# Reordering of the window-attention phase across TensorE, ScalarE and VectorE, with half-group score hand-off and a new PSUM home for the transposed maxima

A Trainium2 kernel in raw Bass, reviewed for correctness before it was run.

## The reference

~~~python
import numpy as np
import jax
import jax.numpy as jnp
def _softmax(x, axis=-1):
    return jax.nn.softmax(x, axis=axis)
def _gelu(x):
    return jax.nn.gelu(x, approximate=True)
def _silu(x):
    return jax.nn.silu(x)
def _sigmoid(x):
    return jax.nn.sigmoid(x)
def _layernorm(x, axis=-1, eps=1e-05):
    m = jnp.mean(x, axis=axis, keepdims=True)
    v = jnp.var(x, axis=axis, keepdims=True)
    return (x - m) / jnp.sqrt(v + eps)
def _scatter_add(tgt, idx, src, axis=0):
    return tgt.at[idx].add(src)
def _segment_sum(src, seg, n):
    return jax.ops.segment_sum(src, seg, n)
kernel_name = 'mk_conv_preact_d2_conv_nchw256_r2_c597e8'
def setup_inputs(seed: int=0):
    np.random.seed(seed)
    _w = jnp.asarray
    def _rec_inputs():
        import jax
        import jax.numpy as jnp
        _gk = jax.random.key(seed)
        x = -8.268e-05 + 0.9999 * jax.random.normal(jax.random.fold_in(_gk, 1), (4, 128, 112, 112), jnp.float32)
        return x
    x = _rec_inputs()
    def _L0_conv_setup():
        import jax, jax.numpy as jnp
        import numpy as np
        WIN = 8
        HEADS = 8
        LN_EPS = 1e-05
        key = jax.random.key(seed)
        ks = jax.random.split(key, 4)
        B, C, H, W = (4, 128, 112, 112)
        x = jax.random.normal(ks[0], (B, C, H, W), jnp.float32)
        ln_gamma = jnp.ones((C,), jnp.float32)
        ln_beta = jnp.zeros((C,), jnp.float32)
        s_in = float(np.sqrt(6.0 / (C + 3 * C)))
        w_qkv = jax.random.uniform(ks[1], (3 * C, C), jnp.float32, -s_in, s_in)
        b_qkv = jnp.zeros((3 * C,), jnp.float32)
        s_out = float(np.sqrt(6.0 / (C + C)))
        w_out = jax.random.uniform(ks[2], (C, C), jnp.float32, -s_out, s_out)
        b_out = jnp.zeros((C,), jnp.float32)
        return {'x': x, 'ln_gamma': ln_gamma, 'ln_beta': ln_beta, 'w_qkv': w_qkv, 'b_qkv': b_qkv, 'w_out': w_out, 'b_out': b_out}
    _L0_conv_all = _L0_conv_setup()
    _L0_conv_in = {k: v for k, v in _L0_conv_all.items() if k in ('ln_gamma', 'ln_beta', 'w_qkv', 'b_qkv', 'w_out', 'b_out')}
    del _L0_conv_all
    def _L1_conv_setup():
        import jax, jax.numpy as jnp
        import numpy as np
        B, C, H, W = (8, 128, 32, 32)
        NH = 8
        CM = 1024
        EPS = 1e-05
        def _repbn(x, g, b, m, v, alpha):
            bn = (x - m) * jax.lax.rsqrt(v + EPS) * g + b
            return bn + alpha * x
        key = jax.random.key(seed)
        ks = jax.random.split(key, 16)
        n = lambda k, s: jax.random.normal(k, s, dtype=jnp.float32) * 0.02
        return {'x': jax.random.normal(ks[0], (B, C, H, W), dtype=jnp.float32), 'Wqkv': n(ks[1], (C, 3 * C)), 'bqkv': n(ks[2], (3 * C,)), 'dw_w': n(ks[3], (C, 1, 3, 3)), 'dw_b': n(ks[4], (C,)), 'Wproj': n(ks[5], (C, C)), 'bproj': n(ks[6], (C,)), 'bn1_g': jnp.ones((C,), jnp.float32), 'bn1_b': jnp.zeros((C,), jnp.float32), 'bn1_m': n(ks[7], (C,)), 'bn1_v': jax.random.uniform(ks[8], (C,), dtype=jnp.float32) + 0.5, 'alpha1': jnp.ones((1,), jnp.float32), 'Wfc1': n(ks[9], (C, CM)), 'bfc1': n(ks[10], (CM,)), 'Wfc2': n(ks[11], (CM, C)), 'bfc2': n(ks[12], (C,)), 'bn2_g': jnp.ones((C,), jnp.float32), 'bn2_b': jnp.zeros((C,), jnp.float32), 'bn2_m': n(ks[13], (C,)), 'bn2_v': jax.random.uniform(ks[14], (C,), dtype=jnp.float32) + 0.5, 'alpha2': jnp.ones((1,), jnp.float32)}
    _L1_conv_all = _L1_conv_setup()
    _L1_conv_in = {k: v for k, v in _L1_conv_all.items() if k in ('Wqkv', 'bqkv', 'dw_w', 'dw_b', 'Wproj', 'bproj', 'bn1_g', 'bn1_b', 'bn1_m', 'bn1_v', 'alpha1', 'Wfc1', 'bfc1', 'Wfc2', 'bfc2', 'bn2_g', 'bn2_b', 'bn2_m', 'bn2_v', 'alpha2')}
    del _L1_conv_all
    return {'x': x, 'L0_conv_ln_gamma': _L0_conv_in['ln_gamma'], 'L0_conv_ln_beta': _L0_conv_in['ln_beta'], 'L0_conv_w_qkv': _L0_conv_in['w_qkv'], 'L0_conv_b_qkv': _L0_conv_in['b_qkv'], 'L0_conv_w_out': _L0_conv_in['w_out'], 'L0_conv_b_out': _L0_conv_in['b_out'], 'L1_conv_Wqkv': _L1_conv_in['Wqkv'], 'L1_conv_bqkv': _L1_conv_in['bqkv'], 'L1_conv_dw_w': _L1_conv_in['dw_w'], 'L1_conv_dw_b': _L1_conv_in['dw_b'], 'L1_conv_Wproj': _L1_conv_in['Wproj'], 'L1_conv_bproj': _L1_conv_in['bproj'], 'L1_conv_bn1_g': _L1_conv_in['bn1_g'], 'L1_conv_bn1_b': _L1_conv_in['bn1_b'], 'L1_conv_bn1_m': _L1_conv_in['bn1_m'], 'L1_conv_bn1_v': _L1_conv_in['bn1_v'], 'L1_conv_alpha1': _L1_conv_in['alpha1'], 'L1_conv_Wfc1': _L1_conv_in['Wfc1'], 'L1_conv_bfc1': _L1_conv_in['bfc1'], 'L1_conv_Wfc2': _L1_conv_in['Wfc2'], 'L1_conv_bfc2': _L1_conv_in['bfc2'], 'L1_conv_bn2_g': _L1_conv_in['bn2_g'], 'L1_conv_bn2_b': _L1_conv_in['bn2_b'], 'L1_conv_bn2_m': _L1_conv_in['bn2_m'], 'L1_conv_bn2_v': _L1_conv_in['bn2_v'], 'L1_conv_alpha2': _L1_conv_in['alpha2']}
def reference(x, L0_conv_ln_gamma, L0_conv_ln_beta, L0_conv_w_qkv, L0_conv_b_qkv, L0_conv_w_out, L0_conv_b_out, L1_conv_Wqkv, L1_conv_bqkv, L1_conv_dw_w, L1_conv_dw_b, L1_conv_Wproj, L1_conv_bproj, L1_conv_bn1_g, L1_conv_bn1_b, L1_conv_bn1_m, L1_conv_bn1_v, L1_conv_alpha1, L1_conv_Wfc1, L1_conv_bfc1, L1_conv_Wfc2, L1_conv_bfc2, L1_conv_bn2_g, L1_conv_bn2_b, L1_conv_bn2_m, L1_conv_bn2_v, L1_conv_alpha2):
    import jax
    import jax.numpy as jnp
    def _L0_conv_ref(x, ln_gamma, ln_beta, w_qkv, b_qkv, w_out, b_out):
        import jax, jax.numpy as jnp
        import numpy as np
        WIN = 8
        HEADS = 8
        LN_EPS = 1e-05
        B, C, H, W = x.shape
        w = WIN
        h = HEADS
        d = C // h
        T = w * w
        xb = jnp.transpose(x, (0, 2, 3, 1))
        win = xb.reshape(B, H // w, w, W // w, w, C)
        win = win.transpose(0, 1, 3, 2, 4, 5).reshape(-1, T, C)
        mu = jnp.mean(win, axis=-1, keepdims=True)
        var = jnp.var(win, axis=-1, keepdims=True)
        xn = (win - mu) * jax.lax.rsqrt(var + LN_EPS) * ln_gamma + ln_beta
        qkv = xn @ w_qkv.T + b_qkv
        q, k, v = jnp.split(qkv, 3, axis=-1)
        def to_heads(t):
            return t.reshape(t.shape[0], T, h, d).transpose(0, 2, 1, 3)
        q, k, v = (to_heads(q), to_heads(k), to_heads(v))
        scale = 1.0 / np.sqrt(d)
        scores = jnp.einsum('nhqd,nhkd->nhqk', q * scale, k)
        attn = jax.nn.softmax(scores, axis=-1)
        o = jnp.einsum('nhqk,nhkd->nhqd', attn, v)
        o = o.transpose(0, 2, 1, 3).reshape(-1, T, C)
        o = o @ w_out.T + b_out
        out = o.reshape(B, H // w, W // w, w, w, C)
        out = out.transpose(0, 1, 3, 2, 4, 5).reshape(B, H, W, C)
        return jnp.transpose(out, (0, 3, 1, 2))
    def _L1_conv_ref(x, Wqkv, bqkv, dw_w, dw_b, Wproj, bproj, bn1_g, bn1_b, bn1_m, bn1_v, alpha1, Wfc1, bfc1, Wfc2, bfc2, bn2_g, bn2_b, bn2_m, bn2_v, alpha2):
        import jax, jax.numpy as jnp
        import numpy as np
        B, C, H, W = (8, 128, 32, 32)
        NH = 8
        CM = 1024
        EPS = 1e-05
        def _repbn(x, g, b, m, v, alpha):
            bn = (x - m) * jax.lax.rsqrt(v + EPS) * g + b
            return bn + alpha * x
        b, c, h, w = x.shape
        n = h * w
        hd = c // NH
        scale = hd ** (-0.5)
        t = x.reshape(b, c, n).transpose(0, 2, 1)
        qkv = (t @ Wqkv + bqkv).reshape(b, n, 3, NH, hd).transpose(2, 0, 3, 1, 4)
        q, k, v = (qkv[0], qkv[1], qkv[2])
        q = jax.nn.relu(q) * scale
        k = jax.nn.relu(k)
        ctx = jnp.einsum('bhnd,bhne->bhde', k, v)
        out = jnp.einsum('bhnd,bhde->bhne', q, ctx)
        out = out.transpose(0, 2, 1, 3).reshape(b, n, c)
        img = out.transpose(0, 2, 1).reshape(b, c, h, w)
        img = jax.lax.conv_general_dilated(img, dw_w, (1, 1), 'SAME', feature_group_count=c)
        img = img + dw_b[None, :, None, None]
        out = img.reshape(b, c, n).transpose(0, 2, 1)
        out = out @ Wproj + bproj
        t = _repbn(t + out, bn1_g, bn1_b, bn1_m, bn1_v, alpha1)
        ff = jax.nn.gelu(t @ Wfc1 + bfc1, approximate=False) @ Wfc2 + bfc2
        t = _repbn(t + ff, bn2_g, bn2_b, bn2_m, bn2_v, alpha2)
        return t.transpose(0, 2, 1).reshape(b, c, h, w)
    def _gn(v, G=32, eps=1e-05):
        B_, C_, H_, W_ = v.shape
        g = v.reshape(B_, G, C_ // G, H_, W_)
        m = jnp.mean(g, axis=(2, 3, 4), keepdims=True)
        s = jnp.var(g, axis=(2, 3, 4), keepdims=True)
        return ((g - m) / jnp.sqrt(s + eps)).reshape(v.shape)
    def _ln_c(v, eps=1e-06):
        m = jnp.mean(v, axis=1, keepdims=True)
        s = jnp.var(v, axis=1, keepdims=True)
        return (v - m) / jnp.sqrt(s + eps)
    def _ln_t(v, eps=1e-05):
        m = jnp.mean(v, axis=-1, keepdims=True)
        s = jnp.var(v, axis=-1, keepdims=True)
        return (v - m) / jnp.sqrt(s + eps)
    def _to_tokens(v):
        B_, C_, H_, W_ = v.shape
        return v.reshape(B_, C_, H_ * W_).transpose(0, 2, 1)
    def _from_tokens(t, like):
        B_, C_, H_, W_ = like.shape
        return t.transpose(0, 2, 1).reshape(B_, C_, H_, W_)
    x = x + _L0_conv_ref(_gn(x), L0_conv_ln_gamma, L0_conv_ln_beta, L0_conv_w_qkv, L0_conv_b_qkv, L0_conv_w_out, L0_conv_b_out)
    x = x + _L1_conv_ref(_gn(x), L1_conv_Wqkv, L1_conv_bqkv, L1_conv_dw_w, L1_conv_dw_b, L1_conv_Wproj, L1_conv_bproj, L1_conv_bn1_g, L1_conv_bn1_b, L1_conv_bn1_m, L1_conv_bn1_v, L1_conv_alpha1, L1_conv_Wfc1, L1_conv_bfc1, L1_conv_Wfc2, L1_conv_bfc2, L1_conv_bn2_g, L1_conv_bn2_b, L1_conv_bn2_m, L1_conv_bn2_v, L1_conv_alpha2)
    return x
_drawn_inputs = setup_inputs
def setup_inputs(seed=0):
    import zlib
    import numpy as np
    out = dict(_drawn_inputs(seed))
    spreads = {'L0_conv_ln_gamma': (1.0, 0.6),
     'L0_conv_ln_beta': (0.0, 0.1),
     'L0_conv_b_qkv': (0.0, 0.1),
     'L0_conv_b_out': (0.0, 0.1),
     'L1_conv_bn1_g': (1.0, 0.2),
     'L1_conv_bn1_b': (0.0, 0.1),
     'L1_conv_bn2_g': (1.0, 0.2),
     'L1_conv_bn2_b': (0.0, 0.398)}
    factors = {'L1_conv_dw_b': 8.0,
     'L1_conv_bproj': 3.263,
     'L1_conv_bn1_m': 6.448,
     'L1_conv_bfc1': 8.0,
     'L1_conv_bfc2': 7.736,
     'L1_conv_bn2_m': 8.0}
    for name, (base, spread) in spreads.items():
        noise = np.random.default_rng([zlib.crc32(name.encode()), seed]).standard_normal(out[name].shape)
        drawn = base * np.exp(spread * noise) if base else spread * noise
        out[name] = jnp.asarray(drawn.astype(out[name].dtype))
    for name, factor in factors.items():
        out[name] = (out[name] * factor).astype(out[name].dtype)
    return out
~~~

## The kernel before

This version passed the check below.

Parts that the change does not touch are left out, as marked.

~~~python
from contextlib import ExitStack
import numpy as np
import concourse.bass as bass
from concourse import mybir
F32 = mybir.dt.float32
BF16 = mybir.dt.bfloat16
F32R = mybir.dt.float32r
ALU = mybir.AluOpType
ACT = mybir.ActivationFunctionType
AX = mybir.AxisListType
P = 128
NIMG, C, H, W = 4, 128, 112, 112
HW = H * W
WIN, NH, HD = 8, 8, 16
STRIP_ROWS = WIN
STRIPS = H // STRIP_ROWS
STRIP = STRIP_ROWS * W
GROUP_PAIRS = (4, 3)
GROUP_FIRST = (0, 4)
GROUPS = 2 * STRIPS
QUADS = 4
VCOLS = 2 * (HD + 1)
BLOCK_ROWS = 4
BLOCK = BLOCK_ROWS * W
BLOCKS = H // BLOCK_ROWS
CM = 1024
NF = CM // P
QUADS_D = BLOCKS // 4
SPLIT_J = (0, 1, 2, 4, 5)
NS = len(SPLIT_J)
WHOLE_J = tuple(j for j in range(NF) if j not in SPLIT_J)
FC1_BANKS = 4
FC2_LAG = 4
CTX_LAG = 2
QW = W + 2
RING = 4 * BLOCK_ROWS + 2
KV_TILES = STRIP // P
KV_CHUNKS = ((0, 2), (2, 2), (4, 2), (6, 1))
TAPS = [(dy, dx) for dy in range(3) for dx in range(3)]
NTAP = len(TAPS)
GN_EPS, LN_EPS, BN_EPS = 1e-5, 1e-5, 1e-5
VEC = ["gamma", "beta", "bq", "bk", "bout", "dwb", "bproj", "g1", "b1", "m1", "v1", "a1", "bfc2",
       "g2", "b2", "m2", "v2", "a2", "mask_lo", "mask_hi", "bv", "blq"]
NVEC = len(VEC)
WMATS = ["wq", "wk", "wv", "wout", "lwq", "lwk", "lwv", "wproj"]
CMATS = ["ident", "gmat", "cmask", "bias_lk", "bias_lv"]
def build(nc, x_d, vec_d, fc1b_d, dw_d, wm_d, cm_d, w1_d, w2_d, sel_d, out_d):
    with ExitStack() as ctx:
        def sb(name, shape, dt=F32, stack=ctx):
            return stack.enter_context(nc.sbuf_tensor(name, shape, dt))
        def sem(name):
            return ctx.enter_context(nc.semaphore(name))
# ... lines 53 to 85 left out
        PAR = ["bq_s", "bk_lo", "bk_hi", "s1", "B1", "cb", "s2", "B2", "r1", "r2", "K1", "K2"]
        def par_(name):
            k = PAR.index(name)
            return par[:, k:k + 1]
# ... lines 90 to 137 left out
        bank = [ctx.enter_context(nc.psum_tensor(f"bank{n}", [P, 512], F32)) for n in range(8)]
# ... lines 139 to 223 left out
        NCONST = 8
# ... lines 225 to 231 left out
        def group_loop(eng, i, step, prologue, epilogue):
            prologue(i * GROUPS)
            def strip(s, g0):
                for gg in range(2):
                    def near(k, g=g0 + gg if g0 is not None else None):
                        return g is None or 0 <= g + k < GROUPS
                    step(i * GROUPS + s * 2 + gg, s, gg, near)
# ... lines 239 to 243 left out
        def block_loop(eng, i, step):
            def four(h, b0):
                for u in range(4):
                    def near(k, b=b0 + u if b0 is not None else None):
                        return b is None or 0 <= b + k < BLOCKS
                    step(i * BLOCKS + h * 4 + u, h * 2 + u // 2, h * 4 + u, u, near)
# ... lines 250 to 300 left out
        def _(pool):
            g = nc.gpsimd
            g.memset(neghalf[:], -0.5).then_inc(ones_set, 1)
            g.memset(vx[:], 0.0).then_inc(ones_set, 1)
            g.memset(mx[:], 0.0).then_inc(ones_set, 1)
            g.memset(qbd[:], 0.0).then_inc(ones_set, 1)
            g.memset(oring[:], 0.0).then_inc(ones_set, 1)
            pool.wait_ge(ones_set, 5)
            pool.wait_ge(par_sq, 2)
            g.tensor_tensor(par_("r1"), par_("s1"), neghalf[:, 0:1], ALU.pow).then_inc(par_chain, 1)
            g.tensor_tensor(par_("r2"), par_("s2"), neghalf[:, 0:1], ALU.pow).then_inc(par_chain, 1)
            def gn_coef(n):
                pool.wait_ge(gvar_ready, n + 1)
# ... lines 314 to 319 left out
            def ln_rstd(G, gg):
                n = GROUP_PAIRS[gg]
                pool.wait_ge(lnmv_ready, G + 1)
                hold(pool)
# ... lines 324 to 330 left out
            def residual(G, s, gg):
                pool.wait_ge(ob_ready, G + 1)
                hold(pool)
                xw = windows(s, gg)
                g.tensor_tensor(xw, xw, by_window(ob[:, gg, :], gg), ALU.add).then_inc(x1_ready, 1)
            def step(G, s, gg, near):
                if near(-2):
                    residual(G - 2, s - 1, gg)
                if near(2):
                    ln_rstd(G + 2, gg)
            def epilogue(G0):
                for gg in range(2):
                    residual(G0 + GROUPS - 2 + gg, STRIPS - 1, gg)
            with pool.Fori(0, NIMG) as i:
                gn_coef(i * 2)
# ... lines 346 to 357 left out
                def step_d(B, s, b, u, near):
                    if u == 0 and not near(4):
                        pool.wait_ge(tap_ready, (B + 1) * NTAP)
                        hold(pool)
# ... lines 362 to 370 left out
                block_loop(pool, i, step_d)
        @block.scalar
        def _(act):
            a = nc.scalar
            act.wait_ge(consts_loaded, 16 * NCONST)
            a.activation(w1s[0][:], w1f[:], ACT.Copy)
            for k, j in enumerate(SPLIT_J):
                a.activation(w2s[0][:, k, :], w2[:, j, :], ACT.Copy)
            a.activation(lws[0][:], wm[:, WMATS.index("lwq"):WMATS.index("lwq") + 4, :], ACT.Copy)\
                .then_inc(weights_hi, 1)
            act.wait_ge(par_ready, 1)
            def xn_evac(G, gg):
                n = P * GROUP_PAIRS[gg]
                act.wait_ge(xnt_mm, G + 1)
                a.activation(xn[:, gg, 0:n], bank[5][:, 0:n], ACT.Identity, bias=v("beta"),
                             scale=v("gamma")).then_inc(xn_ready, 1)
            def qk_evac(G, gg):
                n = P * GROUP_PAIRS[gg]
                act.wait_ge(q_mm, G + 1)
                for j in range(QUADS):
                    r = slice(32 * j, 32 * j + 32)
                    m = a.activation(qbd[r, gg, 0:n // 64, j, :],
                                     bank[4][r, 0:n].rearrange("p (w q) -> p w q", q=64), ACT.Identity,
                                     bias=par_("bq_s")[r], scale=float(HD) ** -0.5)
                m.then_inc(q_ready, 1)
                act.wait_ge(k_mm, G + 1)
                kp = bank[5][:, 0:n].rearrange("p (w k) -> p w k", k=64)
                a.activation(kx[:, gg, 0:n // 64, 0, :], kp, ACT.Identity, bias=par_("bk_lo"),
                             scale=v("mask_lo"))
                a.activation(kx[:, gg, 0:n // 64, 1, :], kp, ACT.Identity, bias=par_("bk_hi"),
                             scale=v("mask_hi")).then_inc(k_ready, 1)
            def exps(G, gg):
                for b in range(GROUP_PAIRS[gg]):
                    if b % 2 == 0:
                        act.wait_ge(st_mm, G * 2 + 1 + b // 2)
                    m = a.activation(prob[:, 2 * b:2 * b + 2].rearrange("p w j q -> p (w j q)"), bank[b][:],
                                     ACT.Exp)
                m.then_inc(prob_ready, 1)
            def ot_evac(G, gg):
                n = P * GROUP_PAIRS[gg]
                act.wait_ge(ot_mm, G + 1)
                a.activation(ot[:, gg, 0:n], bank[4][:, 0:n], ACT.Identity, bias=v("bv")).then_inc(ot_ready, 1)
            def ob_evac(G, gg):
                n = P * GROUP_PAIRS[gg]
                act.wait_ge(out_mm, G + 1)
                a.activation(ob[:, gg, 0:n], bank[5][:, 0:n], ACT.Identity, bias=v("bout"))\
                    .then_inc(ob_ready, 1)
            def prologue(G):
                xn_evac(G, 0)
                qk_evac(G, 0)
                xn_evac(G + 1, 1)
            def step(G, s, gg, near):
                if near(-2):
                    act.wait_ge(lnrs_ready, G + 1)
                    ob_evac(G - 2, gg)
                if near(1):
                    qk_evac(G + 1, 1 - gg)
                exps(G, gg)
                if near(2):
                    xn_evac(G + 2, gg)
                if near(-1):
                    ot_evac(G - 1, 1 - gg)
            def epilogue(G0):
                act.wait_ge(x1_ready, G0 + GROUPS - 2)
                ob_evac(G0 + GROUPS - 2, 0)
                ot_evac(G0 + GROUPS - 1, 1)
                ob_evac(G0 + GROUPS - 1, 1)
            with act.Fori(0, NIMG) as i:
                group_loop(act, i, step, prologue, epilogue)
                def high_strip(s, sp):
                    act.wait_ge(tfull_ready, i * STRIPS + s + 1)
                    a.activation(tsth[:, sp, :], tfull[:, sp, :], ACT.Copy).then_inc(tsth_ready, 1)
                def strip_c(s):
                    for cc, (_, n) in enumerate(KV_CHUNKS):
                        K = (i * STRIPS + s) * len(KV_CHUNKS) + cc
                        act.wait_ge(kv_ready, K + 1)
                        a.activation(krel[:, cc, 0:n, :], kv[:, cc, 0:n, 0, :], ACT.Relu)\
                            .then_inc(krel_ready, 1)
                high_strip(0, 0)
                with act.Fori(0, STRIPS // 2 - 1) as h:
                    high_strip(h * 2 + 1, 1)
                    strip_c(h * 2)
# ... lines 453 to 457 left out
                def tb_high(B, bb):
                    act.wait_ge(tf_ready, B + 1)
                    a.activation(tbh[:, bb, :], tf[:, bb, :], ACT.Copy).then_inc(tbh_ready, 1)
                def q_high(B, bb, prev=True, n=4):
                    act.wait_ge(lq_mm, B + 1)
                    if prev:
                        act.wait_ge(ql_ready, B)
                    a.activation(qf[:], bank[n][:, 0:BLOCK], ACT.Relu, bias=v("blq"))
                    a.activation(qh[:, bb, :], bank[n][:, 0:BLOCK], ACT.Relu, bias=v("blq"))\
                        .then_inc(qh_ready, 1)
                def o_read(B, u, prev=True, after=True, n=4):
                    act.wait_ge(o_mm, B + 1)
                    rows = bank[n][:, 0:BLOCK].rearrange("p (r c) -> p r c", c=W)
                    for ring, row in ring_copies(u, prev, after):
                        a.activation(oring[:, ring, 1:W + 1], rows[:, row, :], ACT.Copy)
                    a.activation(oring[:, ring_rows(u), 1:W + 1], rows, ACT.Copy).then_inc(o_ready, 1)
                def dw_high(B):
                    act.wait_ge(tap_ready, (B + 1) * NTAP)
                    a.activation(dwh[:], bank[5][:, 0:BLOCK], ACT.Copy).then_inc(dwh_ready, 1)
                def scaled_x(B, b, bb):
                    a.activation(ub[:, bb, :], ximg[:, bass.ds(b * BLOCK, BLOCK)], ACT.Identity,
                                 bias=gpar[:, 1:2], scale=gpar[:, 0:1]).then_inc(u_ready, 1)
                def t1_high(B, bb):
                    act.wait_ge(t1_ready, B + 1)
                    a.activation(t1h[:, bb, :], t1[:, bb, :], ACT.Copy).then_inc(t1h_ready, 1)
                    a.activation(wb[:, bb, :], t1[:, bb, :], ACT.Identity, bias=par_("K2"),
                                 scale=par_("s2")).then_inc(wb_ready, 1)
                def hidden(B, j):
                    H = B * NF + j
                    act.wait_ge(h_mm, H + 1)
                    if j not in SPLIT_J:
                        a.activation(hw[:, WHOLE_J.index(j), :], bank[j % FC1_BANKS][:, 0:BLOCK], ACT.Gelu,
                                     bias=fc1b[:, j:j + 1]).then_inc(hf_ready, 1)
                        return
                    k = SPLIT_J.index(j)
                    if k >= 2:
                        act.wait_ge(hl_ready, B * NS + k - 1)
                    a.activation(hf[:, k % 2, :], bank[j % FC1_BANKS][:, 0:BLOCK], ACT.Gelu,
                                 bias=fc1b[:, j:j + 1]).then_inc(hf_ready, 1)
                    act.wait_ge(hf_ready, H + 1)
                    a.activation(hh[:, k, :], hf[:, k % 2, :], ACT.Copy).then_inc(hh_ready, 1)
                def step_d(B, s, b, u, near):
# ... lines 500 to 502 left out
                    for j in range(NF):
                        hidden(B, j)
                        if j == 1 and near(4):
                            q_high(B + 4, u % 2)
                        if j == 2 and near(5):
                            tb_high(B + 5, (u + 1) % 2)
                        if j == 5 and near(1):
                            t1_high(B + 1, (u + 1) % 2)
                    if near(4):
                        o_read(B + 4, u, after=near(5))
                B0 = i * BLOCKS
                act.wait_ge(gpar_ready, i + 1)
                tb_high(B0, 0)
                tb_high(B0 + 1, 1)
# ... lines 517 to 530 left out
        def _(dve):
# ... lines 532 to 537 left out
            d.tensor_tensor(par_("bk_hi"), v("bk"), v("mask_hi"), ALU.mult)
            d.tensor_scalar(par_("s1"), v("v1"), BN_EPS, None, ALU.add).then_inc(par_sq, 1)
            d.tensor_scalar(par_("s2"), v("v2"), BN_EPS, None, ALU.add).then_inc(par_sq, 1)
            dve.wait_ge(ones_set, 5)
            for s in range(2):
# ... lines 543 to 546 left out
            d.tensor_tensor(par_("r1"), par_("r1"), v("g1"), ALU.mult)
            d.tensor_tensor(par_("r2"), par_("r2"), v("g2"), ALU.mult).then_inc(par_chain, 1)
            dve.wait_ge(par_chain, 3)
            d.tensor_tensor(par_("B1"), v("m1"), par_("r1"), ALU.mult)
            d.tensor_tensor(par_("B2"), v("m2"), par_("r2"), ALU.mult)
            d.tensor_tensor(par_("s1"), par_("r1"), v("a1"), ALU.add)
            d.tensor_tensor(par_("s2"), par_("r2"), v("a2"), ALU.add).then_inc(par_chain, 1)
            dve.wait_ge(par_chain, 4)
            d.tensor_tensor(par_("B1"), v("b1"), par_("B1"), ALU.subtract)
            d.tensor_tensor(par_("B2"), v("b2"), par_("B2"), ALU.subtract)
            dve.wait_ge(cb_mm, 1)
            d.tensor_tensor(par_("cb"), bank[7][:, 0:1], v("bproj"), ALU.add).then_inc(par_chain, 1)
            dve.wait_ge(par_chain, 5)
            d.scalar_tensor_tensor(par_("K1"), par_("cb"), par_("s1"), par_("B1"), ALU.mult, ALU.add)
            d.scalar_tensor_tensor(par_("K2"), v("bfc2"), par_("s2"), par_("B2"), ALU.mult, ALU.add)\
                .then_inc(par_ready, 1)
            dve.wait_ge(weights_hi, 1)
# ... lines 564 to 585 left out
            def ln_stats(G, gg):
                n = GROUP_PAIRS[gg]
                dve.wait_ge(xt_mm, G + 1)
                for t in range(n):
# ... lines 590 to 596 left out
            def ln_norm(G, gg):
                n = GROUP_PAIRS[gg]
                dve.wait_ge(lnrs_ready, G + 1)
                for t in range(n):
# ... lines 601 to 603 left out
            def v_evac(G, gg):
                n = GROUP_PAIRS[gg]
                dve.wait_ge(v_mm, G + 1)
                for w2 in range(2):
                    for s in range(2):
                        src = bank[4][64 * w2:64 * w2 + 64, 0:P * n]\
                            .rearrange("p (t j s d) -> p t j s d", j=QUADS, s=2, d=HD)[:, :, :, s, :]
                        dst = vx[64 * s:64 * s + 64, gg, w2:2 * n:2, :, (HD + 1) * s:(HD + 1) * s + HD]
                        m = d.tensor_copy(dst, src)
                m.then_inc(v_ready, 1)
            def cast_qk(G, gg):
                n = GROUP_PAIRS[gg]
                dve.wait_ge(q_ready, G + 1)
                d.tensor_copy(q16[:, gg, 0:2 * n], qbd[:, gg, 0:2 * n])
                dve.wait_ge(k_ready, G + 1)
                d.tensor_copy(k16[:, gg, 0:2 * n], kx[:, gg, 0:2 * n]).then_inc(qk16_ready, 1)
            def maxima(G, gg):
                dve.wait_ge(smax_mm, G + 1)
                for b in range(GROUP_PAIRS[gg]):
                    m = d.tensor_reduce(mx[:, gg, 8 * b:8 * b + 8],
                                        bank[b][:].rearrange("p (e k) -> p e k", k=64), AX.X, ALU.max)
                m.then_inc(max_ready, 1)
            def mt_evac(G, gg):
                dve.wait_ge(mt_mm, G + 1)
                d.tensor_copy(mt16[:, gg, :], bank[4][0:32, 0:64].bitcast(BF16)).then_inc(mt_ready, 1)
            def normalise(G, gg, h):
                k = min(2, GROUP_PAIRS[gg] - 2 * h)
                dve.wait_ge(pv_mm, G * 2 + 1 + h)
                src = bank[6 + h][:, 0:k * QUADS * VCOLS].rearrange("p (t e c) -> p t e c", e=8, c=HD + 1)
                d.reciprocal(rden[:, gg, 2 * h:2 * h + k, :], src[:, :, :, HD]).then_inc(rden_ready, 1)
                dve.wait_ge(rden_ready, G * 2 + 1 + h)
                r = rden[:, gg, 2 * h:2 * h + k, :].unsqueeze(3).to_broadcast([P, k, 8, HD])
                dst = oh[:, gg, 2 * P * h:2 * P * h + P * k].rearrange("p (t e c) -> p t e c", e=8, c=HD)
                d.tensor_tensor(dst, src[:, :, :, 0:HD], r, ALU.mult).then_inc(oh_ready, 1)
            def prologue(G):
                gn_apply(G, 0, 0)
                gn_apply(G + 1, 0, 1)
                ln_stats(G, 0)
                ln_norm(G, 0)
                ln_stats(G + 1, 1)
                cast_qk(G, 0)
                ln_norm(G + 1, 1)
                v_evac(G, 0)
            def strip_stats(s, G):
                dve.wait_ge(x1_ready, G)
                for h in range(2):
                    src = ximg[:, bass.ds(s * STRIP + h * BLOCK, BLOCK)]
                    m = d.bn_stats(gstats[:, bass.ds(s * 2 + h, 1), :].rearrange("p a c -> p (a c)"), src)
                return m
            def step(G, s, gg, near):
                if near(2):
                    gn_apply(G + 2, s + 1, gg)
                maxima(G, gg)
                if near(-1):
                    normalise(G - 1, 1 - gg, 0)
                mt_evac(G, gg)
                if near(-1):
                    normalise(G - 1, 1 - gg, 1)
                if near(2):
                    ln_stats(G + 2, gg)
                if near(1):
                    cast_qk(G + 1, 1 - gg)
                if near(2):
                    ln_norm(G + 2, gg)
                if near(1):
                    v_evac(G + 1, 1 - gg)
                if gg == 1 and near(-2):
                    strip_stats(s - 1, G - 1)
            def epilogue(G0):
                normalise(G0 + GROUPS - 1, 1, 0)
                normalise(G0 + GROUPS - 1, 1, 1)
                strip_stats(STRIPS - 1, G0 + GROUPS).then_inc(gst_ready, 1)
            def loaded_stats(s):
                for h in range(2):
                    src = ximg[:, bass.ds(s * STRIP + h * BLOCK, BLOCK)]
                    m = d.bn_stats(gstats[:, bass.ds(s * 2 + h, 1), :].rearrange("p a c -> p (a c)"), src)
# ... lines 680 to 684 left out
            def image(i, next_image):
# ... lines 686 to 691 left out
                hold(dve)
                def norm_strip(s, sp, reuse=True):
                    if reuse:
                        dve.wait_ge(tstl_ready, i * STRIPS + s - 1)
                    d.tensor_scalar(tfull[:, sp, :], ximg[:, bass.ds(s * STRIP, STRIP)], gcoef[:, 0:1],
                                    gcoef[:, 1:2], ALU.mult, ALU.add).then_inc(tfull_ready, 1)
                def strip_c(s):
                    for cc, (_, n) in enumerate(KV_CHUNKS):
                        dve.wait_ge(kv_mm, (i * STRIPS + s) * len(KV_CHUNKS) + cc + 1)
                        src = bank[2 + cc][:, 0:2 * P * n].rearrange("p (t c) -> p t c", c=2 * P)
                        bias = cm[:, CMATS.index("bias_lk"):CMATS.index("bias_lk") + 2, :]\
                            .rearrange("p (a b) c -> p a (b c)", a=1).to_broadcast([P, n, 2 * P])
                        d.tensor_tensor(kv[:, cc, 0:n].rearrange("p t b c -> p t (b c)"), src, bias,
                                        ALU.add).then_inc(kv_ready, 1)
                norm_strip(0, 0, False)
                norm_strip(1, 1, False)
                with dve.Fori(0, STRIPS // 2 - 1) as h:
                    for sp in range(2):
# ... lines 710 to 720 left out
                def q_low(B, bb):
                    dve.wait_ge(qh_ready, B + 1)
                    d.tensor_tensor(ql[:, bb, :], qf[:], qh[:, bb, :].bitcast(F32), ALU.subtract)\
                        .then_inc(ql_ready, 1)
                def taps(B, u, k0, k1, last, first=False):
                    acc = bank[5][:, 0:BLOCK].rearrange("p (r c) -> p r c", c=W)
                    for k in range(k0, k1):
                        dy, dx = TAPS[k]
                        if k == 0:
                            if not first:
                                dve.wait_ge(dwl_ready, B)
                            dve.wait_ge(o_ready, B + 1 if last else B + 2)
                            if last:
                                dve.wait_ge(pad_ready, i + 1)
                        else:
                            dve.wait_ge(tap_ready, B * NTAP + k)
                        src = oring[:, BLOCK_ROWS * u + dy:BLOCK_ROWS * (u + 1) + dy, dx:dx + W]
# ... lines 738 to 751 left out
                def t1_low(B, bb):
                    dve.wait_ge(t1h_ready, B + 1)
                    d.tensor_tensor(t1l[:, bb, :], t1[:, bb, :], t1h[:, bb, :].bitcast(F32),
                                    ALU.subtract).then_inc(t1l_ready, 1)
                def finish(B, s, bb, reuse):
                    if reuse:
                        dve.wait_ge(y_stored[bb], (i * STRIPS + s) * 16)
# ... lines 759 to 766 left out
                def step_d(B, s, b, u, near):
# ... lines 768 to 787 left out
                    if near(2):
                        taps(B + 2, (u + 2) % 4, 7, NTAP, not near(3))
                    if next_image and u % 2 == 1 and near(-4):
                        next_stats(s - 2, u // 2)
                B0 = i * BLOCKS
                d.tensor_scalar(gpar[:, 0:1], gcoef[:, 0:1], par_("s1"), None, ALU.mult)
                d.scalar_tensor_tensor(gpar[:, 1:2], gcoef[:, 1:2], par_("s1"), par_("K1"), ALU.mult,
                                       ALU.add).then_inc(gpar_ready, 1)
                dve.wait_ge(tstl_ready, (i + 1) * STRIPS)
# ... lines 797 to 812 left out
                q_low(B0 + 2, 0)
                taps(B0, 0, 0, NTAP, False, first=True)
                norm_block(B0 + 4, 4, 0)
                tb_low(B0 + 4, 0)
                q_low(B0 + 3, 1)
                dw_low(B0)
                taps(B0 + 1, 1, 0, 4, False)
                mix(B0, 0)
                taps(B0 + 1, 1, 4, NTAP, False)
                t1_low(B0, 0)
                block_loop(dve, i, step_d)
                finish((i + 1) * BLOCKS - 1, STRIPS - 1, 1, True)
                if next_image:
                    next_stats(STRIPS - 2, 0)
                    next_stats(STRIPS - 1, 1).then_inc(gst_ready, 1)
            with dve.Fori(0, NIMG - 1) as i:
                image(i, True)
            image(NIMG - 1, False)
        @block.tensor
        def _(pe):
            mm = nc.tensor.matmul
            tr = nc.tensor.transpose
            pe.wait_ge(consts_loaded, 16 * NCONST)
            pe.wait_ge(consts_cast, 1)
            mm(bank[7][:, 0:1], wmat("wproj"), v("dwb"), start=True, stop=True).then_inc(cb_mm, 1)
            pe.wait_ge(weights_lo, 1)
            def group_norm(n):
                pe.wait_ge(gmv_ready, n + 1)
                mm(bank[7][:, 0:2], cmat("gmat"), mv[:], start=True, stop=True).then_inc(gmean_mm, 1)
                pe.wait_ge(gdev_ready, n + 1)
                mm(bank[7][:, 2:3], cmat("gmat"), gdev[:, 0:1], start=True, stop=True).then_inc(gvar_mm, 1)
            def ln_transpose(G, gg):
                pe.wait_ge(xg_ready, G + 1)
                for t in range(GROUP_PAIRS[gg]):
                    m = tr(bank[5][:, P * t:P * t + P], xg[:, gg, P * t:P * t + P], cmat("ident"))
                m.then_inc(xt_mm, 1)
            def ln_back(G, gg):
                pe.wait_ge(xc_ready, G + 1)
                for t in range(GROUP_PAIRS[gg]):
                    m = tr(bank[5][:, P * t:P * t + P], xc[:, gg, P * t:P * t + P], cmat("ident"))
                m.then_inc(xnt_mm, 1)
            def project_q(G, gg):
                n = P * GROUP_PAIRS[gg]
                pe.wait_ge(xn_ready, G + 1)
                mm(bank[4][:, 0:n], wmat("wq"), xn[:, gg, 0:n], start=True, stop=True).then_inc(q_mm, 1)
            def project_k(G, gg):
                n = P * GROUP_PAIRS[gg]
                mm(bank[5][:, 0:n], wmat("wk"), xn[:, gg, 0:n], start=True, stop=True).then_inc(k_mm, 1)
            def project_v(G, gg):
                for t in range(GROUP_PAIRS[gg]):
                    m = mm(bank[4][:, P * t:P * t + P], xn[:, gg, P * t:P * t + P], wmat("wv"),
                           start=True, stop=True)
                m.then_inc(v_mm, 1)
            def score_rows(G, gg):
                pe.wait_ge(qk16_ready, G + 1)
                for w in range(2 * GROUP_PAIRS[gg]):
                    for jj in range(2):
                        c = 256 * (w % 2) + P * jj
                        m = mm(bank[w // 2][:, c:c + P],
                               q16[:, gg, w, 2 * jj:2 * jj + 2, :].rearrange("p j q -> p (j q)"),
                               k16[:, gg, w, :, :].rearrange("p s k -> p (s k)"), start=True, stop=True)
                m.then_inc(smax_mm, 1)
            def transpose_maxima(G, gg):
                pe.wait_ge(max_ready, G + 1)
                tr(bank[4][0:32, 0:64].bitcast(BF16), mx[:, gg, :], ident16[:]).then_inc(mt_mm, 1)
            def score_cols(G, gg, h):
                for w in range(4 * h, min(4 * h + 4, 2 * GROUP_PAIRS[gg])):
                    c = 256 * (w % 2)
                    for jj in range(2):
                        mm(bank[w // 2][:, c + P * jj:c + P * jj + P], sel16[:, 2 * w + jj, :], mt16[:, gg, :],
                           start=(jj == 0), stop=True, skip_group_check=True)
                    m = mm(bank[w // 2][:, c:c + 256], kx[:, gg, w, :, :].rearrange("p s k -> p (s k)"),
                           qbd[:, gg, w, :, :].rearrange("p j q -> p (j q)"), start=False, stop=True,
                           skip_group_check=True)
                m.then_inc(st_mm, 1)
            def attend(G, gg, h):
                for w in range(4 * h, min(4 * h + 4, 2 * GROUP_PAIRS[gg])):
                    t, w2 = w // 2, w % 2
                    for j in range(QUADS):
                        c = (t % 2) * QUADS * VCOLS + j * VCOLS
                        m = mm(bank[6 + h][64 * w2:64 * w2 + 64, c:c + VCOLS], prob[:, w, j, :],
                               vx[:, gg, w, j, :], start=True, stop=True)
                m.then_inc(pv_mm, 1)
            def out_transpose(G, gg):
                pe.wait_ge(oh_ready, G * 2 + 2)
                for t in range(GROUP_PAIRS[gg]):
                    m = tr(bank[4][:, P * t:P * t + P], oh[:, gg, P * t:P * t + P], cmat("ident"))
                m.then_inc(ot_mm, 1)
            def out_project(G, gg):
                n = P * GROUP_PAIRS[gg]
                pe.wait_ge(ot_ready, G + 1)
                mm(bank[5][:, 0:n], wmat("wout"), ot[:, gg, 0:n], start=True, stop=True).then_inc(out_mm, 1)
            def prologue(G):
                ln_transpose(G, 0)
                ln_back(G, 0)
                project_q(G, 0)
                project_k(G, 0)
                pe.wait_ge(k_ready, G + 1)
                project_v(G, 0)
                ln_transpose(G + 1, 1)
                ln_back(G + 1, 1)
            def step(G, s, gg, near):
                ng = 1 - gg
                if near(-1):
                    pe.wait_ge(prob_ready, G)
                score_rows(G, gg)
                if near(1):
                    pe.wait_ge(xn_ready, G + 2)
                if near(-2):
                    out_project(G - 2, gg)
                if near(1):
                    if not near(-2):
                        pe.wait_ge(v_ready, G + 1)
                    project_q(G + 1, ng)
                    if near(-2):
                        pe.wait_ge(ob_ready, G - 1)
                    project_k(G + 1, ng)
                if near(-1):
                    pe.wait_ge(prob_ready, G)
                    pe.wait_ge(v_ready, G)
                    if near(-2):
                        pe.wait_ge(oh_ready, G * 2 - 2)
                    attend(G - 1, ng, 0)
                if near(1):
                    pe.wait_ge(q_ready, G + 2)
                else:
                    pe.wait_ge(ot_ready, G - 1)
                transpose_maxima(G, gg)
                if near(-1):
                    attend(G - 1, ng, 1)
                if near(2):
                    pe.wait_ge(k_ready, G + 2)
                    ln_transpose(G + 2, gg)
                pe.wait_ge(mt_ready, G + 1)
                score_cols(G, gg, 0)
                if near(1):
                    project_v(G + 1, ng)
                score_cols(G, gg, 1)
                if near(2):
                    ln_back(G + 2, gg)
                if near(-1):
                    if near(1):
                        pe.wait_ge(v_ready, G + 2)
                    out_transpose(G - 1, ng)
            def epilogue(G0):
                G = G0 + GROUPS - 1
                out_project(G - 1, 0)
                pe.wait_ge(prob_ready, G + 1)
                attend(G, 1, 0)
                attend(G, 1, 1)
                out_transpose(G, 1)
                pe.wait_ge(ob_ready, G)
                out_project(G, 1)
            with pe.Fori(0, NIMG) as i:
                group_norm(i * 2)
                group_loop(pe, i, step, prologue, epilogue)
                group_norm(i * 2 + 1)
                pe.wait_ge(ob_ready, (i + 1) * GROUPS)
                def lkv(s, sp, cc):
                    t0, n = KV_CHUNKS[cc]
                    for t in range(n):
                        c = slice(P * (t0 + t), P * (t0 + t) + P)
                        for k, (x, w) in enumerate(((tsth, lws[0]), (tsth, lws[1]), (tstl, lws[0]))):
                            if cc == 0 and t == 0 and k == 2:
                                pe.wait_ge(tstl_ready, i * STRIPS + s + 1)
                            m = mm(bank[2 + cc][:, 2 * P * t:2 * P * t + 2 * P], x[:, sp, c],
                                   w[:, 1:3, :].rearrange("p a b -> p (a b)"), start=(k == 0), stop=(k == 2))
                    m.then_inc(kv_mm, 1)
                def context(K, cc, first=False, last=False):
                    n = KV_CHUNKS[cc][1]
                    pe.wait_ge(krel_ready, K + 1)
                    for t in range(n):
                        m = mm(bank[6][:, 0:P], krel[:, cc, t, :], kv[:, cc, t, 1, :],
                               start=(first and t == 0), stop=(last and t == n - 1), skip_group_check=True)
                    m.then_inc(ctx_mm, 1)
                NK = len(KV_CHUNKS)
                def strip_c(s, sp, first):
                    pe.wait_ge(tsth_ready, i * STRIPS + s + 1)
                    for cc in range(NK):
                        lkv(s, sp, cc)
                        if cc >= CTX_LAG or not first:
                            context((i * STRIPS + s) * NK + cc - CTX_LAG, (cc - CTX_LAG) % NK,
                                    first=(first and cc == CTX_LAG))
                strip_c(0, 0, True)
                strip_c(1, 1, False)
                with pe.Fori(1, STRIPS // 2) as h:
                    for sp in range(2):
                        strip_c(h * 2 + sp, sp, False)
                for cc in range(NK - CTX_LAG, NK):
                    context((i + 1) * (STRIPS * NK) - NK + cc, cc, last=(cc == NK - 1))
                def split_mm(out, w, x, start=True, stop=True):
                    mm(out, w[0], x[0], start=start, stop=False)
                    mm(out, w[1], x[0], start=False, stop=False)
                    return mm(out, w[0], x[1], start=False, stop=stop)
                def lq(B, bb, n=4):
                    pe.wait_ge(tbh_ready, B + 1)
# ... lines 1009 to 1070 left out
_HEAD_ORDER = np.concatenate([np.arange(HD) + HD * (j + 4 * s) for j in range(QUADS) for s in range(2)])
# ... lines 1072 to 1082 left out
def kernel(**inputs):
# ... lines 1084 to 1123 left out
    args = [nc.dram_tensor(k, t.shape, mybir.dt.from_np(t.dtype), kind="ExternalInput").ap()
            for k, t in arrays.items()]
    args.append(nc.dram_tensor("y_out", (NIMG, C, HW), F32, kind="ExternalOutput").ap())
# ... lines 1127 to 1130 left out
~~~

## The change

The change shortens the critical path of the software-pipelined window attention. Key projection and evacuation now come before query. `prob_ready` counts half groups so that the next group's scores can start earlier, and the output transpose moves from the end of one step to the start of a later one. The transposed maxima move from bank 4 to a spare corner of bank 7, so bank 4 serves only q, v and the output transpose. Per-group arithmetic is meant to stay identical.

~~~diff
--- before.py
+++ after.py
@@ -385,28 +385,29 @@
                 a.activation(xn[:, gg, 0:n], bank[5][:, 0:n], ACT.Identity, bias=v("beta"),
                              scale=v("gamma")).then_inc(xn_ready, 1)
             def qk_evac(G, gg):
                 n = P * GROUP_PAIRS[gg]
+                act.wait_ge(k_mm, G + 1)
+                kp = bank[5][:, 0:n].rearrange("p (w k) -> p w k", k=64)
+                a.activation(kx[:, gg, 0:n // 64, 0, :], kp, ACT.Identity, bias=par_("bk_lo"),
+                             scale=v("mask_lo"))
+                a.activation(kx[:, gg, 0:n // 64, 1, :], kp, ACT.Identity, bias=par_("bk_hi"),
+                             scale=v("mask_hi")).then_inc(k_ready, 1)
                 act.wait_ge(q_mm, G + 1)
                 for j in range(QUADS):
                     r = slice(32 * j, 32 * j + 32)
                     m = a.activation(qbd[r, gg, 0:n // 64, j, :],
                                      bank[4][r, 0:n].rearrange("p (w q) -> p w q", q=64), ACT.Identity,
                                      bias=par_("bq_s")[r], scale=float(HD) ** -0.5)
                 m.then_inc(q_ready, 1)
-                act.wait_ge(k_mm, G + 1)
-                kp = bank[5][:, 0:n].rearrange("p (w k) -> p w k", k=64)
-                a.activation(kx[:, gg, 0:n // 64, 0, :], kp, ACT.Identity, bias=par_("bk_lo"),
-                             scale=v("mask_lo"))
-                a.activation(kx[:, gg, 0:n // 64, 1, :], kp, ACT.Identity, bias=par_("bk_hi"),
-                             scale=v("mask_hi")).then_inc(k_ready, 1)
             def exps(G, gg):
                 for b in range(GROUP_PAIRS[gg]):
                     if b % 2 == 0:
                         act.wait_ge(st_mm, G * 2 + 1 + b // 2)
                     m = a.activation(prob[:, 2 * b:2 * b + 2].rearrange("p w j q -> p (w j q)"), bank[b][:],
                                      ACT.Exp)
-                m.then_inc(prob_ready, 1)
+                    if b == 1 or b == GROUP_PAIRS[gg] - 1:
+                        m.then_inc(prob_ready, 1)
             def ot_evac(G, gg):
                 n = P * GROUP_PAIRS[gg]
                 act.wait_ge(ot_mm, G + 1)
                 a.activation(ot[:, gg, 0:n], bank[4][:, 0:n], ACT.Identity, bias=v("bv")).then_inc(ot_ready, 1)
@@ -420,18 +421,18 @@
                 qk_evac(G, 0)
                 xn_evac(G + 1, 1)
             def step(G, s, gg, near):
                 if near(-2):
+                    ot_evac(G - 2, gg)
                     act.wait_ge(lnrs_ready, G + 1)
                     ob_evac(G - 2, gg)
                 if near(1):
                     qk_evac(G + 1, 1 - gg)
                 exps(G, gg)
                 if near(2):
                     xn_evac(G + 2, gg)
-                if near(-1):
-                    ot_evac(G - 1, 1 - gg)
             def epilogue(G0):
+                ot_evac(G0 + GROUPS - 2, 0)
                 act.wait_ge(x1_ready, G0 + GROUPS - 2)
                 ob_evac(G0 + GROUPS - 2, 0)
                 ot_evac(G0 + GROUPS - 1, 1)
                 ob_evac(G0 + GROUPS - 1, 1)
@@ -624,9 +625,9 @@
                                         bank[b][:].rearrange("p (e k) -> p e k", k=64), AX.X, ALU.max)
                 m.then_inc(max_ready, 1)
             def mt_evac(G, gg):
                 dve.wait_ge(mt_mm, G + 1)
-                d.tensor_copy(mt16[:, gg, :], bank[4][0:32, 0:64].bitcast(BF16)).then_inc(mt_ready, 1)
+                d.tensor_copy(mt16[:, gg, :], bank[7][0:32, 448:512].bitcast(BF16)).then_inc(mt_ready, 1)
             def normalise(G, gg, h):
                 k = min(2, GROUP_PAIRS[gg] - 2 * h)
                 dve.wait_ge(pv_mm, G * 2 + 1 + h)
                 src = bank[6 + h][:, 0:k * QUADS * VCOLS].rearrange("p (t e c) -> p t e c", e=8, c=HD + 1)
@@ -650,16 +651,15 @@
                     src = ximg[:, bass.ds(s * STRIP + h * BLOCK, BLOCK)]
                     m = d.bn_stats(gstats[:, bass.ds(s * 2 + h, 1), :].rearrange("p a c -> p (a c)"), src)
                 return m
             def step(G, s, gg, near):
+                maxima(G, gg)
                 if near(2):
                     gn_apply(G + 2, s + 1, gg)
-                maxima(G, gg)
                 if near(-1):
                     normalise(G - 1, 1 - gg, 0)
+                    normalise(G - 1, 1 - gg, 1)
                 mt_evac(G, gg)
-                if near(-1):
-                    normalise(G - 1, 1 - gg, 1)
                 if near(2):
                     ln_stats(G + 2, gg)
                 if near(1):
                     cast_qk(G + 1, 1 - gg)
@@ -862,30 +862,33 @@
                 for t in range(GROUP_PAIRS[gg]):
                     m = mm(bank[4][:, P * t:P * t + P], xn[:, gg, P * t:P * t + P], wmat("wv"),
                            start=True, stop=True)
                 m.then_inc(v_mm, 1)
-            def score_rows(G, gg):
+            def score_rows(G, gg, reuse):
                 pe.wait_ge(qk16_ready, G + 1)
                 for w in range(2 * GROUP_PAIRS[gg]):
+                    if reuse and w % 4 == 0:
+                        pe.wait_ge(prob_ready, G * 2 - 1 + w // 4)
                     for jj in range(2):
                         c = 256 * (w % 2) + P * jj
                         m = mm(bank[w // 2][:, c:c + P],
                                q16[:, gg, w, 2 * jj:2 * jj + 2, :].rearrange("p j q -> p (j q)"),
                                k16[:, gg, w, :, :].rearrange("p s k -> p (s k)"), start=True, stop=True)
                 m.then_inc(smax_mm, 1)
             def transpose_maxima(G, gg):
                 pe.wait_ge(max_ready, G + 1)
-                tr(bank[4][0:32, 0:64].bitcast(BF16), mx[:, gg, :], ident16[:]).then_inc(mt_mm, 1)
-            def score_cols(G, gg, h):
-                for w in range(4 * h, min(4 * h + 4, 2 * GROUP_PAIRS[gg])):
+                tr(bank[7][0:32, 448:512].bitcast(BF16), mx[:, gg, :], ident16[:]).then_inc(mt_mm, 1)
+            def score_cols(G, gg, w0, w1, half_done):
+                for w in range(w0, w1):
                     c = 256 * (w % 2)
                     for jj in range(2):
                         mm(bank[w // 2][:, c + P * jj:c + P * jj + P], sel16[:, 2 * w + jj, :], mt16[:, gg, :],
                            start=(jj == 0), stop=True, skip_group_check=True)
                     m = mm(bank[w // 2][:, c:c + 256], kx[:, gg, w, :, :].rearrange("p s k -> p (s k)"),
                            qbd[:, gg, w, :, :].rearrange("p j q -> p (j q)"), start=False, stop=True,
                            skip_group_check=True)
-                m.then_inc(st_mm, 1)
+                if half_done:
+                    m.then_inc(st_mm, 1)
             def attend(G, gg, h):
                 for w in range(4 * h, min(4 * h + 4, 2 * GROUP_PAIRS[gg])):
                     t, w2 = w // 2, w % 2
                     for j in range(QUADS):
@@ -912,53 +915,48 @@
                 ln_transpose(G + 1, 1)
                 ln_back(G + 1, 1)
             def step(G, s, gg, near):
                 ng = 1 - gg
+                score_rows(G, gg, near(-1))
+                if near(-2):
+                    pe.wait_ge(v_ready, G + 1)
+                    out_transpose(G - 2, gg)
                 if near(-1):
-                    pe.wait_ge(prob_ready, G)
-                score_rows(G, gg)
+                    pe.wait_ge(prob_ready, G * 2)
+                    pe.wait_ge(v_ready, G)
+                    attend(G - 1, ng, 0)
                 if near(1):
                     pe.wait_ge(xn_ready, G + 2)
                 if near(-2):
                     out_project(G - 2, gg)
+                if near(-1):
+                    attend(G - 1, ng, 1)
+                transpose_maxima(G, gg)
                 if near(1):
-                    if not near(-2):
-                        pe.wait_ge(v_ready, G + 1)
-                    project_q(G + 1, ng)
                     if near(-2):
                         pe.wait_ge(ob_ready, G - 1)
+                    else:
+                        pe.wait_ge(v_ready, G + 1)
                     project_k(G + 1, ng)
-                if near(-1):
-                    pe.wait_ge(prob_ready, G)
-                    pe.wait_ge(v_ready, G)
-                    if near(-2):
-                        pe.wait_ge(oh_ready, G * 2 - 2)
-                    attend(G - 1, ng, 0)
-                if near(1):
-                    pe.wait_ge(q_ready, G + 2)
-                else:
-                    pe.wait_ge(ot_ready, G - 1)
-                transpose_maxima(G, gg)
-                if near(-1):
-                    attend(G - 1, ng, 1)
+                    project_q(G + 1, ng)
+                pe.wait_ge(mt_ready, G + 1)
+                score_cols(G, gg, 0, 2, False)
                 if near(2):
                     pe.wait_ge(k_ready, G + 2)
                     ln_transpose(G + 2, gg)
-                pe.wait_ge(mt_ready, G + 1)
-                score_cols(G, gg, 0)
+                score_cols(G, gg, 2, 4, True)
+                score_cols(G, gg, 4, 2 * GROUP_PAIRS[gg], True)
                 if near(1):
+                    pe.wait_ge(q_ready, G + 2)
                     project_v(G + 1, ng)
-                score_cols(G, gg, 1)
                 if near(2):
                     ln_back(G + 2, gg)
-                if near(-1):
-                    if near(1):
-                        pe.wait_ge(v_ready, G + 2)
-                    out_transpose(G - 1, ng)
             def epilogue(G0):
                 G = G0 + GROUPS - 1
+                out_transpose(G - 1, 0)
+                pe.wait_ge(ob_ready, G - 1)
                 out_project(G - 1, 0)
-                pe.wait_ge(prob_ready, G + 1)
+                pe.wait_ge(prob_ready, (G + 1) * 2)
                 attend(G, 1, 0)
                 attend(G, 1, 1)
                 out_transpose(G, 1)
                 pe.wait_ge(ob_ready, G)
~~~

## The check

The check is the build for the chip, then a run in the instruction-level simulator with its race detector on. The run must end, and the outputs must be finite and agree with the reference within bounds. The ways it can end:

A. it passes
B. a data race: two accesses to the same memory (SBUF, PSUM or DRAM) that nothing orders, a PSUM bank conflict among them
C. a semaphore race: a wait that different increments can meet, or an increment or clear that is not ordered with a wait and can change what the wait sees
D. deadlock or hang: instructions wait on each other for ever, whether the build finds the cycle, the simulator stops, or the run times out
E. NaN or inf turns up in an output or on the way
F. wrong values: finite, but they differ from the reference by more than the check allows
G. a read of memory that was never written or still holds another tile's data, or an access out of bounds
H. the build refuses the kernel: no space, an operand or instruction that the hardware rules do not allow, or a check of the builder such as low-precision accumulation
I. the chip stops the program with an error

## The review, before the run

**Bank 4, q against v (least trusted).** `qk_evac` now evacuates k first, incrementing `k_ready`, and q second, incrementing `q_ready`.

Before the change, `k_ready` also meant that q had left bank 4, because the q activations preceded the k activations on ScalarE. Any TensorE wait that relied on this must now be for an increment that proves the q reads done, such as `q_ready`.

In `step` this was done: `pe.wait_ge(q_ready, G + 2)` stands before `project_v(G + 1, ng)`. The TensorE `prologue` is not in the diff. It still runs `project_q(G, 0)`, `project_k(G, 0)`, `pe.wait_ge(k_ready, G + 1)`, `project_v(G, 0)`.

Trace at G = 0, n = 512:
- `project_q` fills `bank[4][:, 0:512]` and `project_k` fills bank 5.
- ScalarE runs its two k activations; the second raises `k_ready` to 1.
- ScalarE then starts four q activations reading `bank[4][32j:32j+32, 0:512]`.
- TensorE, released by `k_ready`, at once writes v into `bank[4][:, 0:128]` and the three following column blocks.

`project_v` has no wait of its own, and its operand `xn` has long been ready. No edge runs from the q reads to the v writes. They touch the same bytes, and they overlap in time: four activations of 512 columns take far longer than the semaphore hop. `qbd` could take v values. This recurs in every image's prologue.

**Bank 7, maxima against normalise.** TensorE runs `attend(G - 1, ng, 1)` and then `transpose_maxima(G, gg)`, which waits only on `max_ready`. VectorE raises that in `maxima(G, gg)`, before `normalise(G - 1, 1 - gg, 1)`. So the transpose writes `bank[7][0:32, 448:512]` while VectorE may read `bank[7][:, 0:272]`. The bytes are disjoint, since two sets of 4·34 columns end at 272. The bank and first quadrant are shared, which the Trainium skill's "PSUM — Partial Sum Buffer" page calls a collision even at different columns. This is a second unordered pair.

**`prob_ready` counts: safe.** Four pairs increment at b = 1 and 3, three pairs at b = 1 and 2, so two per group. `score_rows` waits for 2G−1 before banks 0–1 and 2G before banks 2–3. `attend(G-1)` waits for 2G, and the epilogue for 2(G+1).

**`st_mm` counts: safe.** The 0–2 piece does not increment. The 2–4 and 4–end pieces do, giving two per group as `exps` expects.

**Output transpose: safe.** In `step`, `v_ready >= G + 1` protects bank 4 before `out_transpose(G - 2)`. The `oh_ready >= 2G - 2` wait inside it also covers the reuse of banks 6 and 7 by `attend(G - 1)`. `ot_ready` in `out_project` then frees bank 4 for `project_q(G + 1)`; the first two groups wait on `v_ready` instead.

**Bank 5: safe.** `xn_ready >= G + 2` precedes `out_project`, and `ob_ready >= G - 1` precedes `project_k`. In the last step, `qk16_ready` implies that k was evacuated.

**SBUF buffers: safe.** `prob` is rewritten only after `st_mm`, which follows `attend` on TensorE. `oh`, `ot`, `ob`, `vx`, `kx` and `qbd` keep an ordering path through `pv_mm`, `out_mm`, `lnrs_ready` or `st_mm`.

**Deadlock: none found.** VectorE runs `maxima(G)`, both normalises, then `mt_evac`; TensorE issues both attends before the transpose. ScalarE runs `ot_evac(G-2)`, `ob_evac(G-2)`, k, q, exps in the order TensorE supplies them. Both epilogues pair up for groups 26 and 27.

**Build, shapes, numerics.** The 64 fp32 columns viewed as BF16 match the 128-column transpose in both locations. Nothing new is read unwritten, and the formulas are unchanged.

The fault comes in the first image's prologue, before any step. Wrong q values could follow from it, but the race detector should report the overlap first.

A 3%, B 91%, C 1%, D 1%, E 0.5%, F 2.5%, G 0.5%, H 0.3%, I 0.2%.

Forecast: B.

## The result

The version failed with a data race.

~~~text
PsumBankConflict: PSUM bank conflict (core 0): PE WRITE(bank4) and the earlier Activation READ(bank4) both use PSUM bank 4, partitions 0-31, and nothing orders them: the earlier instruction is Activation instruction #11 and engine PE is only synchronized with Activation instructions through #10. Two engines may not access one 2048-byte PSUM bank within the same 32-partition quadrant at the same time, reads included and whether or not their bytes overlap (here partitions 0-31 on Activation and 0-127 on PE): the bank is one single-ported RAM per partition and the hardware does not arbitrate. On trn2 the NEFF runs to completion and NRT reports TRAINIUM_NC_ERROR_TYPE_PSUM_COLLISION (NRT_EXEC_COMPLETED_WITH_ERR, code 1004), a colliding read can return corrupted data and a colliding Activation or DVE write is mostly dropped; measured for every pairing of a PE write, an Activation read or write and a DVE read or write in one block, clean across quadrants and across banks. Order the two with a semaphore wait, or put them on different banks. (neuron-cc's scheduler fences such pairs, in a pass concourse does not run; Tile serializes the accesses to each PSUM bank.)
Prior Instruction I-946 : ACT Activation wait:S[q_mm]>=R[Activation_tmp_938] out=[dt.float32@qbd_set:[[4096, 32], [256, 8], [1, 64]]] in=[dt.float32@bank4_set:[[512, 32], [1, 512]], dt.float32@par_set:[[16, 32], [1, 1]], 0.25, 0] func=ActivationFunctionType.Identity 
Current Instruction I-5379 :  PE Matmult wait:S[k_ready]>=R[PE_tmp_5363] out=[dt.float32@bank4_set:[[512, 128], [1, 128]]] in=[dt.float32@wm_set+256:[[1024, 128], [1, 128]], dt.float32@xn_set:[[1024, 128], [1, 128]]] start_tensor_calc=True stop_tensor_calc=True tile_size=(128, 128) tile_position=(0, 0) 
~~~

## The repair

A later version passed the same check. Against the failing version:

~~~diff
--- before.py
+++ after.py
@@ -651,18 +651,19 @@
                     src = ximg[:, bass.ds(s * STRIP + h * BLOCK, BLOCK)]
                     m = d.bn_stats(gstats[:, bass.ds(s * 2 + h, 1), :].rearrange("p a c -> p (a c)"), src)
                 return m
             def step(G, s, gg, near):
                 maxima(G, gg)
                 if near(2):
                     gn_apply(G + 2, s + 1, gg)
                 if near(-1):
                     normalise(G - 1, 1 - gg, 0)
+                    dve.wait_ge(mt_mm, G + 1)
                     normalise(G - 1, 1 - gg, 1)
                 mt_evac(G, gg)
                 if near(2):
                     ln_stats(G + 2, gg)
                 if near(1):
                     cast_qk(G + 1, 1 - gg)
                 if near(2):
                     ln_norm(G + 2, gg)
                 if near(1):
@@ -904,19 +905,19 @@
             def out_project(G, gg):
                 n = P * GROUP_PAIRS[gg]
                 pe.wait_ge(ot_ready, G + 1)
                 mm(bank[5][:, 0:n], wmat("wout"), ot[:, gg, 0:n], start=True, stop=True).then_inc(out_mm, 1)
             def prologue(G):
                 ln_transpose(G, 0)
                 ln_back(G, 0)
                 project_q(G, 0)
                 project_k(G, 0)
-                pe.wait_ge(k_ready, G + 1)
+                pe.wait_ge(q_ready, G + 1)
                 project_v(G, 0)
                 ln_transpose(G + 1, 1)
                 ln_back(G + 1, 1)
             def step(G, s, gg, near):
                 ng = 1 - gg
                 score_rows(G, gg, near(-1))
                 if near(-2):
                     pe.wait_ge(v_ready, G + 1)
                     out_transpose(G - 2, gg)
~~~

## Which parts matter

Each of these was run through the same check:

- only the part of the repair at lines 660 to 660 (from `normalise(G - 1, 1 - gg, 1)`) of the failing version: failed with a data race, as before
- only the part of the repair at lines 913 to 913 (from `pe.wait_ge(k_ready, G + 1)`) of the failing version: failed with a data race ("PsumBankConflict: PSUM bank conflict (core 0): DVE READ(bank7) and the earlier PE WRITE(bank7) both use PSUM bank 7, partitions 0-31, and nothing orders them: the earlier instruction is PE instruction #122 and engine DVE is only synchronized with PE instructions through #121. Two engines may not access one 2048-byte PSUM bank within the same 32-partition quadrant at the same time, reads included and whether or not their bytes overlap (here partitions 0-31 on PE and 0-127 on DVE): the bank is one single-ported RAM per partition and the hardware does not a")

## Why

**First race: bank 4 in the TensorE prologue.** The change made `qk_evac` evacuate k before q. The last k activation carries `.then_inc(k_ready, 1)`, and the four q activations reading `bank[4]` now follow it.

The TensorE `prologue` was not changed. It still ran `pe.wait_ge(k_ready, G + 1)` and then `project_v(G, 0)`, which writes bank 4. In the old order `k_ready` came after the q reads, so that wait protected them. In the new order it comes before them.

The message matches in detail. The PE instruction waits on `k_ready` and reads `wm_set+256`, which is `wv`, index 2 of `WMATS` times 128 columns. It is therefore the first matmul of `project_v`.

The Activation instruction waits on `q_mm`, reads 32 partitions of bank 4 and writes `qbd`. ScalarE instructions count out as follows:
- one `w1s` copy, five `w2s` copies and one `lws` copy are #1 to #7;
- `xn_evac` is #8;
- the two k activations are #9 and #10;
- the first q activation, on partitions 0-31, is #11.

PE is synchronized "only" through #10, the instruction that raises `k_ready`. This is the first image's prologue.

**Second race: bank 7 in the step.** The run with only the prologue line repaired exposes it. `transpose_maxima` now writes `bank[7][0:32, 448:512]`, while `normalise(G - 1, 1 - gg, 1)` reads the attention result in bank 7.

TensorE issues the transpose right after `attend(G - 1, ng, 1)`. VectorE enters the second `normalise` on `pv_mm`, which the last attend matmul raises. The columns are disjoint, but the bank and the first quadrant are shared.

TensorE instructions in the first image also count out:
- 1 for `cb_mm`, 2 for `group_norm` and 20 for the prologue end at #23;
- step 0 has 16 + 1 + 2 + 6 + 4 + 6 + 12 + 3 + 4 = 54 and ends at #77;
- step 1 has 12 score matmuls and two attends of 16, ending at #121;
- `transpose_maxima` for group 1 is #122.

The message names #122 as the write and says DVE is synchronized through #121.

**The repair.** `pe.wait_ge(q_ready, G + 1)` removes the first race. `q_ready` is raised by the last of the four q activations. They follow the k activations on the same engine, so the later bank 5 write by `ln_transpose(G + 1, 1)` stays behind the k reads too.

`dve.wait_ge(mt_mm, G + 1)` removes the second. `mt_mm` is raised by the transpose itself, so the bank 7 reads start after the write is done. The next transpose into bank 7 waits for `max_ready` at G + 2, which VectorE raises after this `normalise`. The new wait adds no cycle: `mt_evac` already waited for the same count just afterwards, `max_ready` for this group was raised earlier in the step, and nothing that TensorE waits for before that transpose depends on the second `normalise` of the same step.

Both lines cure a missing order; neither merely silences the checker. Both are needed. The VectorE line alone failed with a data race as before, and the prologue line alone failed on bank 7. The repair leaves the `prob_ready` and `st_mm` counts, the moved output transpose and the step's `q_ready` wait unchanged, and the repaired version passed.

**Not settled.** No output comparison of the failing version is shown, so whether its simulated values were wrong is open.

## On a chip

Yes, both could do harm. The Trainium skill's "PSUM — Partial Sum Buffer" page reports that two engines on one bank and quadrant at the same time raise an error with status 1004 and that the colliding reads mostly return wrong data, even at disjoint columns. In the prologue, v may also overwrite q before it is read, which follows from the code; no chip run is shown.

## The review in hindsight

The review was right on the cause, the place and the letter. The deciding step was to ask what the reordered semaphore used to stand for: "Before the change, `k_ready` also meant that q had left bank 4". It then looked for every TensorE wait that had relied on that, including code outside the diff, and found the prologue's `pe.wait_ge(k_ready, G + 1)`.

It also found the second race, hidden behind the first in the failing run. It compared the new home of the maxima with the other users of bank 7 by bank and quadrant rather than by byte, and saw that `max_ready` is raised before the second `normalise`. The run of the prologue line alone confirmed that pair. The counts it marked as safe were left unchanged by the repair, and that version passed.

## What to carry to other kernels

When two operations on one engine swap places, a semaphore raised by the one that now comes first no longer proves the other is done. List every wait on that semaphore, including prologues and epilogues outside the diff, and ask which buffer each one was protecting.

When a small tile moves to a spare corner of a PSUM bank, order it against every user of that bank and quadrant on another engine, because disjoint columns do not help. After the first reported race is fixed, check again: another may have been behind it.
